# A change to a kernel

A Trainium2 kernel in Tile for eight cores. Each change is traced through the code before it is run; then its result is given, and at the end why.

## The inputs

From the reference program:

~~~python
kernel_name = 'mk_macaron_d1_jaxref_r4_55c593'
_drawn_inputs = setup_float32
def setup_float32(seed: int=0):
    np.random.seed(seed)
    _w = jnp.asarray
    def _L0_attn_setup():
        import jax, jax.numpy as jnp
        import numpy as np
        B, L, D = (4, 512, 512)
        E, N, DT, DC = (1024, 16, 128, 4)
        EPS = 1e-05
        key = jax.random.key(0)
        ks = jax.random.split(key, 12)
        s = lambda k, shape, scale: jax.random.normal(k, shape, jnp.float32) * scale
        return {'x': jax.random.normal(ks[0], (B, L, D), jnp.float32), 'norm_w': jnp.ones((D,), jnp.float32), 'W_skip': s(ks[1], (E, D), 0.02), 'W_in': s(ks[2], (E, D), 0.02), 'conv_w': s(ks[3], (E, 1, DC), 0.1), 'conv_b': jnp.zeros((E,), jnp.float32), 'Wd1': s(ks[4], (DT, E), 0.02), 'Wd2': s(ks[5], (E, DT), 0.02), 'bd2': jnp.zeros((E,), jnp.float32), 'WB': s(ks[6], (N, E), 0.02), 'WC': s(ks[7], (N, E), 0.02), 'A_log': s(ks[8], (E, N), 0.5), 'W_D': jnp.ones((E,), jnp.float32), 'W_out': s(ks[9], (D, E), 0.02)}
    _L0_attn_in = _L0_attn_setup()
    def _L0_ffn_setup():
        import jax, jax.numpy as jnp
        import numpy as np
        def _sparsify_2to4(h):
            B, S, I = h.shape
            g = h.reshape(B, S, I // 4, 4)
            a = jnp.abs(g)
            _, idx = jax.lax.top_k(a, 2)
            pos = jnp.arange(4)
            mask = (pos == idx[..., 0:1]) | (pos == idx[..., 1:2])
            return (g * mask.astype(g.dtype)).reshape(B, S, I)
        key = jax.random.key(0)
        k1, k2, k3, k4 = jax.random.split(key, 4)
        B, S, H, I = (4, 512, 512, 2048)
        x = jax.random.normal(k1, (B, S, H), dtype=jnp.float32)
        w_gate = jax.random.normal(k2, (H, I), dtype=jnp.float32) / np.sqrt(H)
        w_up = jax.random.normal(k3, (H, I), dtype=jnp.float32) / np.sqrt(H)
        w_down = jax.random.normal(k4, (I, H), dtype=jnp.float32) / np.sqrt(I)
        return {'x': x, 'w_gate': w_gate, 'w_up': w_up, 'w_down': w_down}
    _L0_ffn_in = _L0_ffn_setup()
    _d = {'L0_attn_x': _L0_attn_in['x'], 'L0_attn_norm_w': _L0_attn_in['norm_w'], 'L0_attn_W_skip': _L0_attn_in['W_skip'], 'L0_attn_W_in': _L0_attn_in['W_in'], 'L0_attn_conv_w': _L0_attn_in['conv_w'], 'L0_attn_conv_b': _L0_attn_in['conv_b'], 'L0_attn_Wd1': _L0_attn_in['Wd1'], 'L0_attn_Wd2': _L0_attn_in['Wd2'], 'L0_attn_bd2': _L0_attn_in['bd2'], 'L0_attn_WB': _L0_attn_in['WB'], 'L0_attn_WC': _L0_attn_in['WC'], 'L0_attn_A_log': _L0_attn_in['A_log'], 'L0_attn_W_D': _L0_attn_in['W_D'], 'L0_attn_W_out': _L0_attn_in['W_out'], 'L0_ffn_w_gate': _L0_ffn_in['w_gate'], 'L0_ffn_w_up': _L0_ffn_in['w_up'], 'L0_ffn_w_down': _L0_ffn_in['w_down']}
    _x0 = _d['L0_attn_x']
    _d['L0_attn_x'] = jax.random.normal(jax.random.fold_in(jax.random.key(0), 1), (8, 512, 512), dtype=_x0.dtype)
    del _x0
    return _d
def setup_float32(seed=0):
    import zlib
    import numpy as np
    out = dict(_drawn_inputs(seed))
    spreads = {'L0_attn_norm_w': (1.0, 0.2),
     'L0_attn_conv_b': (0.0, 0.1),
     'L0_attn_bd2': (0.0, 0.1),
     'L0_attn_W_D': (1.0, 0.2)}
    factors = {}
    for name, (base, spread) in spreads.items():
        noise = np.random.default_rng([zlib.crc32(name.encode()), seed]).standard_normal(out[name].shape)
        drawn = base * np.exp(spread * noise) if base else spread * noise
        out[name] = jnp.asarray(drawn.astype(out[name].dtype))
    for name, factor in factors.items():
        out[name] = (out[name] * factor).astype(out[name].dtype)
    return out
def setup_inputs():
    return {k: jnp.asarray(v).astype(jnp.bfloat16) for k, v in setup_float32(0).items()}
~~~

## The kernel

This version passes the check below. Parts that the changes do not touch are left out, as marked.

~~~python
import contextlib
import concourse.bass as bass
import concourse.tile as tile
from concourse import mybir
A = mybir.AluOpType
F = mybir.ActivationFunctionType
BF = mybir.dt.bfloat16
F32 = mybir.dt.float32
F16 = mybir.dt.float16
U16 = mybir.dt.uint16
ENG = mybir.EngineType
P = 128
L, D, I, E, N, DT = 512, 512, 2048, 1024, 16, 128
H = L // 2
ET = E // P
HS = 16.0
EPS = 1e-5
NG = 4
S = H + 2
RESET = 1e25
def input_shard_spec():
    return {"L0_attn_x": (("core_a", "core_b", "hbm"), None, None)}
def kernel(tc, ins, outs):
# ... lines 24 to 26 left out
    with (
        tc.sbuf_pool(name="const", bufs=1, reuse_waits="tile") as cp,
        tc.sbuf_pool(name="wts", bufs=1, reuse_waits="tile") as wp,
        tc.sbuf_pool(name="res", bufs=1, reuse_waits="tile") as rp,
        contextlib.ExitStack() as early,
        tc.psum_pool(name="psb", bufs=1) as pp,
        tc.tile_pool(name="scr", bufs=1, space=bass.MemoryType.DRAM) as dp,
        tc.manual_schedule(engines={ENG.PE, ENG.Activation, ENG.DVE, ENG.Pool, ENG.SP}),
    ):
        ep0 = early.enter_context(tc.sbuf_pool(name="early0", bufs=1, side="right", reuse_waits="tile"))
        x_sb = ep0.tile([P, 4, D], BF, name="x_sb")
        xr = x[0].rearrange("(m p two) d -> two m p d", two=2, p=P)
        for m in range(4):
            (nc.sync if m < 2 else nc.scalar).dma_start(out=x_sb[:, m, :], in_=xr[m // 2, m % 2])
        negA = cp.tile([P, ET, N], F32, name="negA")
        alog = cp.tile([P, ET, N], BF, name="alog")
        with nc.allow_non_contiguous_dma(reason="small parameter"):
            nc.scalar.dma_start(out=alog[:], in_=ins["L0_attn_A_log"].rearrange("(t p) n -> p t n", p=P))
        tiny = cp.tile([P, 4], F32, name="tiny")
# ... lines 46 to 48 left out
        ident = cp.tile([P, P], BF, name="ident")
        nc.gpsimd.memset(ident[:], 0.0)
        nc.gpsimd.affine_select(
            out=ident[:], in_=ident[:], compare_op=A.not_equal, fill=1.0, base=0,
            pattern=[[-1, P]], channel_multiplier=1,
        )
        mhalf = cp.tile([P, 1], F32, name="mhalf")
        nc.gpsimd.memset(mhalf[:], -0.5)
        ones16 = cp.tile([N, P], BF, name="ones16")
        nc.gpsimd.memset(ones16[:], 1.0)
        warm = cp.tile([P, 512], BF, name="warm")
        nc.vector.memset(warm[:], 0.0)
        wg = [(wp if g < 3 else ep0).tile([P, 4, 512], BF, name=f"wg{g}") for g in range(4)]
        wu = [(wp if g < 3 else ep0).tile([P, 4, 512], BF, name=f"wu{g}") for g in range(4)]
        wd = ep0.tile([P, 4, 4, D], BF, name="wd")
        wgr = ins["L0_ffn_w_gate"].rearrange("(p k) i -> p k i", k=4)
        wur = ins["L0_ffn_w_up"].rearrange("(p k) i -> p k i", k=4)
        for g in range(4):
            nc.sync.dma_start(out=wg[g][:], in_=wgr[:, :, g * 512 : (g + 1) * 512])
            nc.sync.dma_start(out=wu[g][:], in_=wur[:, :, g * 512 : (g + 1) * 512])
        praw = {}
        def params(name, shape, src):
            raw = cp.tile([P, *shape], BF, name=name + "_r")
            with nc.allow_non_contiguous_dma(reason="small parameter"):
                nc.sync.dma_start(out=raw[:], in_=src)
            t = cp.tile([P, *shape], F32, name=name)
            praw[name] = (t, raw)
            return t
# ... lines 77 to 84 left out
        WskT = ep0.tile([P, 4, E], BF, name="WskT")
        xT2 = ep0.tile([P, 4, L], BF, name="xT2")
        ep = early.enter_context(tc.sbuf_pool(name="early", bufs=1, side="right", reuse_waits="tile"))
        WinT = ep.tile([P, 4, E], BF, name="WinT")
        dgc = ep.tile([P, ET, 4, P], BF, name="dgc")
        WoT = wp.tile([P, ET, D], BF, name="WoT")
        Wd1T = ep.tile([P, ET, DT], BF, name="Wd1T")
        Wd2T = ep.tile([P, E], BF, name="Wd2T")
        WBCT = ep.tile([P, ET + 3, 2 * N], BF, name="WBCT")
        dgD = wp.tile([P, ET, P], BF, name="dgD")
        nc.gpsimd.memset(WBCT[:, ET:, :], 0.0)
        for k in range(4):
            nc.sync.dma_start_transpose(out=WinT[:, k, :], in_=ins["L0_attn_W_in"][:, k * P : (k + 1) * P])
# ... lines 98 to 107 left out
        x1 = rp.tile([P, 4, D], F32, name="x1")
        PT = {}
        for i in range(2):
            PT[6 + i] = pp.tile([P, 512], F32, name=f"B{i}")
        def wides(pool, pre, n):
            for i in range(n):
                PT[f"w{i}"] = pool.tile([P, 4, H], F32, name=f"{pre}w{i}")
        def banks(pool, pre, ids):
            for i in ids:
                PT[i] = pool.tile([P, 512], F32, name=f"{pre}b{i}")
        def wide(i):
            return PT[f"w{i}"][:]
        def bank(i):
            return PT[i][:]
        def ln_stats(src, sp, m, eps):
            mv = sp.tile([P, 2], F32, name="mv", tag="mv", bufs=4)
            r = sp.tile([P, 1], F32, name="r", tag="r", bufs=4)
            ve = sp.tile([P, 1], F32, name="ve", tag="ve", bufs=4)
            st = sp.tile([P, 6], F32, name="st", tag="st", bufs=4)
            nc.vector.bn_stats(st[:], src[:, m, :])
            nc.vector.bn_aggr(mv[:], st[:])
            nc.gpsimd.tensor_scalar(ve[:], mv[:, 1:2], eps, None, A.add)
            nc.gpsimd.tensor_tensor(r[:], ve[:], mhalf[:], op=A.pow)
            return mv, r
        def ln_apply(src, dst, m, mvr):
            mv, r = mvr
            nc.vector.tensor_scalar(dst[:, m, :], src[:, m, :], mv[:, 0:1], r[:], A.subtract, A.mult)
        def pe_transpose(xln, b, m, strided):
            pt = bank(b).bitcast(BF)[:, 0 : 4 * P].rearrange("p (k c) -> p k c", k=4)
            for k in range(4):
                src = xln[:, m, k::4] if strided else xln[:, m, k * P : (k + 1) * P]
                nc.tensor.transpose(pt[:, k, :], src, ident[:])
            return pt
        def evac(pt, xT, m):
            nc.vector.tensor_copy(xT[:, :, m * P : (m + 1) * P], pt)
        rot = [0]
        def gu_mm(xT, g, c0, w, o=0):
            pts = []
            for w_ in (wg, wu):
                i = rot[0] % 3
                rot[0] += 1
                pt = wide(i)[:, :, o : o + w]
                for kk in range(4):
                    for k in range(4):
                        nc.tensor.matmul(
                            pt[:, kk, :], w_[g][:, k, kk::4],
                            xT[:, k, c0 : c0 + w], start=k == 0, stop=k == 3, skip_group_check=True,
                        )
                pts.append(pt)
            return pts
        def gu_post(fp, pts, hs, g, c0, w, fast):
            pg, pu = pts
            def tl(name, n, dt):
                return fp.tile([P, n, H], dt, name=name, tag=name, bufs=2)[:, :, 0:w]
            s = tl("s", 4, BF)
            nc.scalar.activation(s, pg, F.Silu)
            uv = tl("uv", 4, F16)
            nc.scalar.activation(uv, pu, F.Copy, scale=1.0 / HS)
            h = tl("h", 4, F16)
            nc.vector.tensor_tensor(h, uv, s, op=A.mult)
            key = tl("key", 4, U16)
            for kk in range(4):
                nc.vector.tensor_scalar(
                    key[:, kk, :], h[:, kk, :].bitcast(U16), 0x7FFC, 3 - kk, A.bitwise_and, A.bitwise_or
                )
            mx = tl("mx", 2, U16)
            mn = tl("mn", 2, U16)
            nc.vector.tensor_tensor(mx, key[:, 0:2, :], key[:, 2:4, :], op=A.max)
            nc.vector.tensor_tensor(mn, key[:, 0:2, :], key[:, 2:4, :], op=A.min)
            ta = tl("ta", 1, U16)
            tb = tl("tb", 1, U16)
            nc.vector.tensor_tensor(ta, mx[:, 0:1, :], mx[:, 1:2, :], op=A.min)
            nc.vector.tensor_tensor(tb, mn[:, 0:1, :], mn[:, 1:2, :], op=A.max)
            nc.vector.tensor_tensor(ta, ta, tb, op=A.max)
            mask = tl("mask", 4, F16)
            nc.vector.tensor_tensor(mask, key, ta.to_broadcast([P, 4, w]), op=A.is_ge)
            (nc.vector if fast else nc.gpsimd).tensor_tensor(hs[g][:, :, c0 : c0 + w], h, mask, op=A.mult)
        def gu(fp, xT, hs, g, c0, w, fast=False):
            gu_post(fp, gu_mm(xT, g, c0, w), hs, g, c0, w, fast)
        def down_mm(wd, hs, m, b, gs):
            po = bank(b)
            for g in gs:
                for kk in range(4):
                    nc.tensor.matmul(
                        po, hs[g][:, kk, m * P : (m + 1) * P], wd[:, g, kk, :],
                        start=g == 0 and kk == 0, stop=g == 3 and kk == 3, skip_group_check=True,
                    )
            return po
        ALL = range(4)
        f1ps = contextlib.ExitStack()
        with tc.sbuf_pool(name="f1", bufs=1, reuse_waits="tile") as fp:
            p6 = f1ps.enter_context(tc.psum_pool(name="psf1", bufs=1, reuse_waits="tile"))
            wides(p6, "f", 3)
            for i in range(14):
                nc.tensor.matmul(bank(6), warm[:, 0:P], warm[:], start=True, stop=True)
            xln = fp.tile([P, 4, D], BF, name="xln")
            xT = fp.tile([P, 4, L], BF, name="xT")
            hs = [fp.tile([P, 4, L], F16, name=f"hs{g}") for g in range(4)]
            def ln_half(hf):
                ms = (2 * hf, 2 * hf + 1)
                mvs = [ln_stats(x_sb, fp, m, EPS) for m in ms]
                for m, mvr in zip(ms, mvs):
                    ln_apply(x_sb, xln, m, mvr)
            def tr_half(hf):
                for m in (2 * hf, 2 * hf + 1):
                    evac(pe_transpose(xln, 6 + (m + 1) % 2, m, True), xT, m)
            ln_half(0)
            tr_half(0)
            pts0 = gu_mm(xT, 0, 0, H)
            ln_half(1)
            tr_half(1)
            nc.vector.tensor_scalar(negA[:], negA[:], -1.0, -1e-22, A.mult, A.min)
            def mk_dgc(t):
                nc.gpsimd.tensor_tensor(
                    dgc[:, t], ident[:].unsqueeze(1).to_broadcast([P, 4, P]),
                    praw["convw"][1][:, t, :].unsqueeze(2).to_broadcast([P, 4, P]), op=A.mult,
                )
            for g in ALL:
                pts = gu_mm(xT, g, 0, H) if g else pts0
                if g == 2:
                    for t, raw in praw.values():
                        nc.gpsimd.tensor_copy(t[:], raw[:])
                    nc.gpsimd.tensor_scalar(normw[:], normw[:], (1.0 + EPS) ** -0.5, None, A.mult)
                if g >= 2:
                    for t in range(2 * (g - 2), 2 * (g - 1)):
                        mk_dgc(t)
                gu_post(fp, pts, hs, g, 0, H, False)
            for g in ALL:
                pts = gu_mm(xT, g, H, H)
                if g < 3:
                    for t in range(4 + g, 5 + g if g < 2 else 8):
                        mk_dgc(t)
                for W in (WinT, WskT):
                    nc.vector.tensor_scalar(W[:, g, :], W[:, g, :], normw[:, g : g + 1], None, A.mult)
                gu_post(fp, pts, hs, g, H, H, g == 3)
            xln2 = fp.tile([P, 4, D], BF, name="xln2")
            E2 = EPS * EPS / (1.0 + EPS)
            def evac_x1(m, po):
                nc.vector.scalar_tensor_tensor(x1[:, m, :], po, 0.5 * HS, x_sb[:, m, :], A.mult, A.add)
            po = [None] * 4
# ... lines 248 to 257 left out
            def proj(t, cs):
                for k in range(4):
                    nc.tensor.matmul(
                        bank(2 + t % 4)[:, cs], WinT[:, k, t * P : (t + 1) * P], xT2[:, k, cs],
                        start=k == 0, stop=k == 3, skip_group_check=True,
                    )
# ... lines 264 to 281 left out
            nc.gpsimd.tensor_tensor(
                dgD[:], ident[:].unsqueeze(1).to_broadcast([P, ET, P]),
                praw["wD"][1][:].unsqueeze(2).to_broadcast([P, ET, P]), op=A.mult,
            )
        with tc.sbuf_pool(name="mam", bufs=1, reuse_waits="tile") as mp:
            u = mp.tile([P, ET, L], BF, name="u")
            gt = mp.tile([P, ET, L], BF, name="gt")
            dgB = mp.tile([P, 2, N, P], BF, name="dgB")
            dgC = mp.tile([P, 2, 2, N, P], BF, name="dgC")
            dgE = mp.tile([P, 2, N - NG, P], BF, name="dgE")
            Bbc = mp.tile([P, NG, H], BF, name="Bbc")
            Cbc = mp.tile([P, NG, 2, H], BF, name="Cbc")
            cbb = mp.tile([P, H], BF, name="cbb")
            dl = mp.tile([P, ET, 3, S], BF, name="dl")
            du = mp.tile([P, ET, L], BF, name="du")
            bt = mp.tile([P, 6, 2 * N, 2], BF, name="bt")
            nc.gpsimd.memset(dl[:, :, 0, H:], 0.0)
            nc.gpsimd.memset(dl[:, :, 2, 1:2], RESET)
            dut, vt = {}, {}
            C2 = mp.tile([N, H], BF, name="C2")
            cbs = mp.tile([N, H], BF, name="cbs")
            def diags(dst, src, n):
                nc.vector.tensor_tensor(
                    dst.rearrange("p n (c w) -> p n c w", w=2),
                    ident[:].rearrange("p (c w) -> p c w", w=2).unsqueeze(1).to_broadcast([P, n, P // 2, 2]),
                    src.unsqueeze(2).to_broadcast([P, n, P // 2, 2]), op=A.mult,
                )
            def mk_dgB(n0, n):
                for lb in range(2):
                    diags(dgB[:, lb, n0 : n0 + n, :], bt[:, 2 + lb, n0 : n0 + n, :], n)
            def pool_dgC(a_, lb):
                for n0 in range(0, N, NG):
                    nc.gpsimd.tensor_tensor(
                        dgC[:, a_, lb, n0 : n0 + NG, :], ident[:].unsqueeze(1).to_broadcast([P, NG, P]),
                        bt[:, (2 if a_ else 4) + lb, N + n0 : N + n0 + NG, 0:1].to_broadcast([P, NG, P]), op=A.mult,
                    )
            def mk_dgE(lb):
                diags(dgE[:, lb], bt[:, lb, NG:N, :], N - NG)
            def mk_dgC(a_, lb):
                diags(dgC[:, a_, lb], bt[:, (2 if a_ else 4) + lb, N:, :], N)
            def s_tr(t):
                dut[t] = mp.tile([P, 2, P], BF, name="duT", tag="duT", bufs=3)
                nc.sync.dma_start_transpose(out=dut[t][:], in_=du[:, t, H:])
            def s_v(t):
                vt[t] = mp.tile([P, H], BF, name="v", tag="v", bufs=2)
                nc.gpsimd.tensor_tensor(vt[t][:], du[:, t, 0:H], cbb[:], op=A.mult)
            with tc.sbuf_pool(name="m1", bufs=1, reuse_waits="tile") as sp:
                p1 = bank(0)
                pBCw = bank(1)
                pBC = pBCw[0 : 2 * N, :]
                ups = {}
                def conv(t):
                    up = ups[t]
                    last = t == ET - 1
                    pc = bank(6 + t % 2).rearrange("p (a k) -> p a k", a=2)
                    taps = [(0, 2, 1, 1), (0, 0, 1, 0), (1, 2, 0, 2), (1, 0, 0, 1)]
                    if last:
                        for c in (3, 1):
                            nc.tensor.matmul(
                                pc, dgc[:, t, c, :], up[:, :, (c + 1) // 2 : (c + 1) // 2 + H],
                                start=c == 3, stop=False, skip_group_check=True,
                            )
                    for i, (oh, c, ih, off) in enumerate(taps):
                        nc.tensor.matmul(
                            pc[:, oh, :], dgc[:, t, c, :], up[:, ih, off : off + H],
                            start=i == 0 and not last, stop=i == len(taps) - 1, skip_group_check=True,
                        )
                    src = pc
                    if not last:
                        src = sp.tile([P, 2, H], F32, name="cu", tag="cu", bufs=2)[:]
                        nc.vector.scalar_tensor_tensor(src, up[:, :, 2:], convw[:, t, 3:4], pc, A.mult, A.add)
                        nc.vector.scalar_tensor_tensor(src, up[:, :, 1 : 1 + H], convw[:, t, 1:2], src, A.mult, A.add)
                    nc.scalar.activation(
                        u[:, t, :].rearrange("p (a k) -> p a k", a=2), src, F.Silu, bias=convb[:, t : t + 1]
                    )
                def acc(t):
                    st, sp_ = t == 0, t == ET - 1
                    nc.tensor.matmul(p1, Wd1T[:, t, :], u[:, t, :], start=st, stop=sp_, skip_group_check=True)
                    nc.tensor.matmul(pBCw, WBCT[:, t : t + 4, :].rearrange("p t n -> p (t n)"), u[:, t, :], start=st, stop=sp_, skip_group_check=True)
                for t in range(ET + 3):
                    if t < ET:
# ... lines 363 to 365 left out
                        up = sp.tile([P, 2, H + 2], BF, name="up", tag="up", bufs=4)
# ... lines 367 to 373 left out
                BC = sp.tile([2 * N, L], BF, name="BC")
                d1 = sp.tile([P, L], BF, name="d1")
# ... lines 376 to 378 left out
                scr = dp.tile([2 * N, L], BF, name="scr")
                nc.sync.dma_start(out=scr[:], in_=BC[:])
                nc.sync.dma_start(out=C2[:], in_=scr[N:, 0:H])
                def ld_B(dst, n0):
                    nc.sync.dma_start(out=dst, in_=scr[n0 : n0 + NG, 0:H].unsqueeze(0).to_broadcast([P, NG, H]))
                ld_B(Bbc[:], 0)
                def ld_C(dst, n0):
                    for a_, c0 in ((1, H), (0, 1)):
                        nc.sync.dma_start(
                            out=dst[:, :, a_, :],
                            in_=scr[N + n0 : N + n0 + NG, c0 : c0 + H].unsqueeze(0).to_broadcast([P, NG, H]),
                        )
                ld_C(Cbc, N - NG)
                def sbank(t):
                    return 2 + t % 4 if t < 6 else t
                def skip_mm(i):
                    t, k = i // 4, i % 4
                    nc.tensor.matmul(
                        bank(sbank(t)), WskT[:, k, t * P : (t + 1) * P], xT2[:, k, :],
                        start=k == 0, stop=k == 3, skip_group_check=True,
                    )
                    if k == 3 and t < 6:
                        nc.vector.tensor_copy(gt[:, t, :], bank(sbank(t)))
                def dview(t):
                    flat = dl[:, t].rearrange("p a s -> p (a s)")
                    return flat[:, 0 : 2 * (S + 1)].rearrange("p (a s) -> p a s", s=S + 1)[:, :, 0:H]
                def delta(t):
                    pd = bank(6 + t % 2)
                    nc.tensor.matmul(pd, Wd2T[:, t * P : (t + 1) * P], d1[:], start=True, stop=True, skip_group_check=True)
                    nc.scalar.activation(
                        dview(t), pd.rearrange("p (a k) -> p a k", a=2), F.Softplus, bias=bd2[:, t : t + 1]
                    )
                def dsum(t):
                    nc.gpsimd.tensor_tensor(dl[:, t, 2, 2 : H + 1], dl[:, t, 0, 1:H], dl[:, t, 1, 2 : H + 1], op=A.add)
                def dmul(t):
                    (nc.gpsimd if 1 <= t < 5 else nc.vector).tensor_tensor(
                        du[:, t, :].rearrange("p (a k) -> p a k", a=2), dview(t),
                        u[:, t, :].rearrange("p (a k) -> p a k", a=2), op=A.mult,
                    )
                def skips(n):
                    pos[0] = min(4 * ET, pos[0] + n)
                    for i in range(pos[0] - n, pos[0]):
                        skip_mm(i)
                pos = [0]
                skips(3)
                for t in range(ET):
                    delta(t)
                    if t == 0:
                        ptb = bank(1).bitcast(BF)[:, 0 : 12 * N].rearrange("p (a n) -> p a n", a=6)
                        for lb in range(6):
                            c0 = lb * P if lb < 4 else 1 + (lb - 4) * P
                            nc.tensor.transpose(ptb[:, lb, :], BC[:, c0 : c0 + P], ident[0 : 2 * N, 0 : 2 * N])
                        nc.vector.tensor_copy(bt[:], ptb.unsqueeze(3).to_broadcast([P, 6, 2 * N, 2]))
                        dsum(0)
                        dmul(0)
                        s_tr(0)
                    skips(1)
                    if t == 1:
                        mk_dgB(0, 4)
                        mk_dgC(1, 0)
                    if t == 4:
                        nc.vector.tensor_tensor(cbs[:], BC[0:N, 0:H], C2[:], op=A.mult)
                    if 1 <= t < 5:
                        dmul(t)
                mk_dgE(0)
                skips(6)
                nc.tensor.matmul(bank(1)[:, 0:H], ones16[:], cbs[:], start=True, stop=True, skip_group_check=True)
                nc.vector.tensor_copy(cbb[:], bank(1)[:, 0:H])
                mk_dgB(4, 12)
                skips(4)
# ... lines 449 to 451 left out
            with (
                tc.sbuf_pool(name="m3z", bufs=1, side="right", reuse_waits="tile") as zp,
                tc.sbuf_pool(name="m3", bufs=1, side="right", reuse_waits="tile") as sp,
            ):
                pyps = contextlib.ExitStack()
# ... lines 457 to 460 left out
                GPT = N // NG
                G = ET * GPT
                at, bet, qt, pbt_, hwt, hTt, pyt, tht = ({} for _ in range(8))
                def s_exp(g):
                    t, n0 = g // GPT, (g % GPT) * NG
                    a = at[g] = sp.tile([P, 3, NG, H], F16, name="a", tag="a", bufs=5)
                    rows = 2 if prod(g) else 3
                    for j in range(NG):
                        nc.scalar.activation(
                            a[:, 0:rows, j, :], dl[:, t, 0:rows, 1 : H + 1], F.Exp, scale=negA[:, t, n0 + j : n0 + j + 1]
                        )
                def prod(g):
                    return g >= GPT and g % GPT == 2
                def rpath(g):
                    return g >= GPT and g % GPT != 0
                def s_prod(g):
                    a = at[g]
                    nc.gpsimd.memset(a[:, 2, :, 0:1], 0.0)
                    nc.gpsimd.tensor_tensor(a[:, 2, :, 1:H], a[:, 0, :, 0 : H - 1], a[:, 1, :, 1:H], op=A.mult)
                def s_be(g):
                    t, ng = g // GPT, g % GPT
                    b = bet[g] = sp.tile([P, NG, H], BF, name="be", tag="be", bufs=2)
                    nc.gpsimd.tensor_tensor(
                        b[:], (bb[ng] if g < GPT and ng else Bbc)[:],
                        du[:, t, 0:H].unsqueeze(1).to_broadcast([P, NG, H]), op=A.mult,
                    )
                def s_py(t):
                    py = pyt[t] = bank(t % 2)
                    nc.tensor.matmul(py, dgD[:, t, :], u[:, t, :], start=True, stop=False, skip_group_check=True)
                    nc.tensor.matmul(py[:, 0:H], ident[:], vt[t][:], start=False, stop=False, skip_group_check=True)
                def s_q(g):
                    t, n0 = g // GPT, (g % GPT) * NG
                    q = qt[g] = sp.tile([P, NG, H], BF, name="q", tag="q", bufs=2)
                    if rpath(g):
                        nc.vector.tensor_tensor(
                            q[:], at[g][:, 1], du[:, t, 0:H].unsqueeze(1).to_broadcast([P, NG, H]), op=A.mult
                        )
                        rT = qt[g] = sp.tile([P, NG, 2, P], BF, name="rT", tag="rT", bufs=4)
                        nc.sync.dma_start_transpose(
                            out=rT[:].rearrange("p n b e -> p (n b) e"), in_=q[:].rearrange("p n k -> p (n k)")
                        )
                    else:
                        nc.vector.tensor_tensor(q[:], at[g][:, 1], bet[g][:], op=A.mult)
                def s_pb(g):
                    t, n0 = g // GPT, (g % GPT) * NG
                    q = qt[g]
                    pb = pbt_[g] = wide(g % 2)
                    for j in range(0, NG, 2):
                        for lb in range(2):
                            nc.tensor.matmul(
                                pb[:, j : j + 2, lb * P : (lb + 1) * P], dut[t][:, lb, :],
                                dgB[:, lb, n0 + j : n0 + j + 2, :], start=lb == 0, stop=False, skip_group_check=True,
                            )
                    if rpath(g):
                        for j in range(NG):
                            for lb in range(2):
                                nc.tensor.matmul(
                                    pb[:, j, lb * P : (lb + 1) * P], q[:, j, lb, :], dgE[:, lb, n0 + j - NG, :],
                                    start=False, stop=True, skip_group_check=True,
                                )
                        return
                    for j in range(0, NG, 2):
                        nc.tensor.matmul(pb[:, j : j + 2, :], ident[:], q[:, j : j + 2, :], start=False, stop=True, skip_group_check=True)
                def s_scan(g):
                    t, n0 = g // GPT, (g % GPT) * NG
                    a = at[g]
                    hw = hwt[g] = zp.tile([P, 2, NG, H], BF, name="hw", tag="hw", bufs=4)
                    nc.vector.tensor_tensor_scan(
                        hw[:, 1].rearrange("p n k -> p (n k)"), a[:, 2].rearrange("p n k -> p (n k)"),
                        pbt_[g].rearrange("p n k -> p (n k)"), 0.0, A.mult, A.add,
                    )
                def w_pool(g):
                    return 1 <= g < G - 2 and (g < 6 or g % GPT != 3)
                def s_w(g, eng):
                    if g == G - 2:
                        s_hT(g - 1)
                    hTt[g] = zp.tile([P, 2, NG, 2, P], BF, name="hT", tag="hT", bufs=5)
                    eng.tensor_tensor(hwt[g][:, 0], at[g][:, 0], hwt[g][:, 1], op=A.mult)
                    if g >= GZ:
                        for a_ in (1, 0):
                            (nc.vector if g == G - 1 else nc.gpsimd).tensor_tensor(
                                hTt[g][:, a_].rearrange("p n b e -> p n (b e)"), hwt[g][:, a_],
                                (Cbc if g == G - 1 else cb2[0])[:, :, a_, :], op=A.mult,
                            )
                def s_hT(g, a_=None):
                    dst, src = hTt[g], hwt[g]
                    if a_ is None:
                        nc.sync.dma_start_transpose(
                            out=dst[:].rearrange("p a n b e -> p (a n b) e"), in_=src[:].rearrange("p a n k -> p (a n k)")
                        )
                    else:
                        nc.sync.dma_start_transpose(
                            out=dst[:, a_].rearrange("p n b e -> p (n b) e"), in_=src[:, a_].rearrange("p n k -> p (n k)")
                        )
                def s_acc(g):
                    fin = g % GPT == GPT - 1
                    t, n0 = g // GPT, (g % GPT) * NG
                    py, hT = pyt[t], hTt[g]
                    for a_ in (1, 0):
                        for j in range(NG):
                            last = fin and j == NG - 1 and a_ == 0
                            if g >= GZ:
                                z = hT[:, a_, j].rearrange("p b e -> p (b e)")
                                c0, w = (H, H) if a_ else (1, H - 1)
                                nc.tensor.matmul(
                                    py[:, c0 : c0 + w], ident[:], z[:, 0:w], start=False, stop=last, skip_group_check=True
                                )
                                continue
                            for lb in range(2):
                                c0 = H + lb * P if a_ else 1 + lb * P
                                w = P - 1 if not a_ and lb else P
                                nc.tensor.matmul(
                                    py[:, c0 : c0 + w], hT[:, a_, j, lb, :], dgC[:, a_, lb, n0 + j, 0:w],
                                    start=False, stop=last and lb == 1, skip_group_check=True,
                                )
                def s_tanh(t):
                    th = tht[t] = sp.tile([P, L], BF, name="th", tag="th", bufs=2)
                    nc.scalar.activation(th[:], gt[:, t, :], F.Tanh, scale=0.5)
                def s_out(t):
                    for hf in range(2) if t == ET - 1 else range(1):
                        cs = slice(hf * H, (hf + 1) * H) if t == ET - 1 else slice(0, L)
                        th = tht[t][:, cs]
                        nc.vector.scalar_tensor_tensor(th, th, 1.0, pyt[t][:, cs], A.add, A.mult)
                        nc.vector.tensor_tensor(gt[:, t, cs], th, gt[:, t, cs], op=A.mult)
                OB = (6, 7, 4, 5)
                def outproj(m, ts):
                    for t in ts:
                        nc.tensor.matmul(
                            bank(OB[m]), gt[:, t, m * P : (m + 1) * P], WoT[:, t, :],
                            start=t == 0, stop=t == ET - 1, skip_group_check=True,
                        )
                def ok(g):
                    return 0 <= g < G
                LAG = 4
                QS = 3
                GZ = G - 2
                cb2 = []
                accd = [0]
                def accs(upto):
                    while accd[0] <= upto:
                        g = accd[0]
                        s_acc(g)
                        if g % GPT == GPT - 1:
                            outs_due.append(g // GPT)
                        accd[0] += 1
                def keep_warm(n):
                    for _ in range(n):
                        nc.tensor.matmul(wide(0)[:, 0:2, :], warm[:, 0:P], warm[:], start=True, stop=True, skip_group_check=True)
                def leads(i):
                    if i < 2:
                        return (i + 1,)
                    if i < 4:
                        return (2 * i - 1, 2 * i)
                    return (i + 3,)
                outs_due = []
                done = []
                for i in range(-3, G):
                    if ok(i + 4) and i > -3:
                        s_exp(i + 4)
                    if i == -3:
                        s_exp(0)
                        bb = {}
                        for ng in range(1, GPT):
                            bb[ng] = sp.tile([P, NG, H], BF, name="bb", tag="rT", bufs=4)
                            ld_B(bb[ng][:], ng * NG)
                        s_be(0)
                        s_be(1)
                        s_v(0)
                        dsum(1)
                        s_be(2)
                        s_exp(1)
                    elif i == -2:
                        s_be(3)
                    elif i == -1:
                        s_q(0)
                        s_pb(0)
                        s_tr(1)
                    elif ok(i + 4) and not rpath(i + 4):
                        s_be(i + 4)
                    if i >= QS and ok(i + 1):
                        s_pb(i + 1)
                    if ok(i):
                        s_scan(i)
                        for g in leads(i):
                            if ok(g):
                                s_q(g)
                        if i < QS:
                            s_pb(i + 1)
                        if not w_pool(i):
                            s_w(i, nc.vector)
                        if w_pool(i):
                            s_w(i, nc.gpsimd)
                        for g in leads(i):
                            if ok(g) and prod(g):
                                s_prod(g)
                        if i == G - 4:
                            spare = sp.tile([P, 3, NG, H], F16, name="a", tag="a", bufs=5)
                            cb2.append(spare[:, 0:2].rearrange("p r n k -> p n r k").bitcast(BF))
                            ld_C(cb2[0], N - 2 * NG)
                        if ok(i - 1) and i < G - 2:
                            s_hT(i - 1)
                        if i % GPT == 1 and 2 + i // GPT < ET:
                            dsum(2 + i // GPT)
                        if i % GPT == 3 and 5 <= 3 + i // GPT < ET:
                            dmul(3 + i // GPT)
                        if i < 3:
                            mk_dgC(*((0, 0), (1, 1), (0, 1))[i])
                        if 2 <= i < 4:
                            nc.vector.tensor_copy(gt[:, 4 + i, :], bank(4 + i))
                        if i == 3:
                            mk_dgE(1)
                        if i % GPT == GPT - 2:
                            s_tanh(i // GPT)
                    if i > 0 and ok(i + 4) and (i + 4) % GPT == 0:
                        s_tr((i + 4) // GPT)
                    if ok(i + 2) and i + 2 > 0 and (i + 2) % GPT == 0:
                        s_v((i + 2) // GPT)
                    due, outs_due[:] = list(outs_due), []
                    for t in due:
                        s_out(t)
                    if i == G - 1:
                        keep_warm(4)
                    accs(i - LAG + (i >= G - 2))
                    if i >= 0 and i % GPT == 1:
                        s_py(i // GPT)
                    for t in done:
                        outproj(0, [t])
# ... lines 688 to 707 left out
        with (
            tc.sbuf_pool(name="gath", bufs=1, reuse_waits="tile") as gp,
            tc.sbuf_pool(name="f2", bufs=1, reuse_waits="tile") as fp,
        ):
            mine = gp.tile([P, 4, D], BF, name="mine")
            pieces = [(0, 0, D), (1, 0, D), (2, 0, D), (3, 0, D // 2), (3, D // 2, D)]
            every = [gp.tile([P, 8, c1 - c0], BF, name=f"every{j}") for j, (m, c0, c1) in enumerate(pieces)]
            for w_, wr, nm in ((wg, wgr, "wg3b"), (wu, wur, "wu3b")):
                w_[3] = fp.tile([P, 4, 512], BF, name=nm)
                nc.sync.dma_start(out=w_[3][:], in_=wr[:, :, 3 * 512 :])
            wd2 = fp.tile([P, 4, 4, D], BF, name="wd2")
            for g in range(4):
                nc.sync.dma_start(out=wd2[:, g, :, :], in_=wdr[g])
            xln = fp.tile([P, 4, D], BF, name="xlnb")
            xT = fp.tile([P, 4, L], BF, name="xTb")
            hs = [fp.tile([P, 4, L], F16, name=f"hsb{g}") for g in range(4)]
            mvs = {}
            def x1_add(m):
                nc.vector.scalar_tensor_tensor(x1[:, m, :], bank(OB[m]), 0.5, x1[:, m, :], A.mult, A.add)
# ... lines 727 to 739 left out
            with tc.collective(replica_groups=[list(range(8))], shared_outs=[e[:] for e in every], sems=5) as cc:
                orr = out.rearrange("r (m p two) d -> two m p r d", two=2, p=P)
                def finish(m, po):
                    for j, (m_, c0, c1) in enumerate(pieces):
                        if m_ != m:
                            continue
                        nc.vector.scalar_tensor_tensor(
                            mine[:, m, c0:c1], po[:, c0:c1], 0.5 * HS, x1[:, m, c0:c1], A.mult, A.add
                        )
                        inc = cc.remote_dma_broadcast_einops(
                            every[j][:], mine[:, m, c0:c1], remote_sem=cc.sems[j], repeat="R p f -> S p R f"
                        )
                        cc.wait_inc(cc.sems[j], inc, acquire=[every[j][:]])
                        nc.sync.dma_start(out=orr[m // 2, m % 2][:, :, c0:c1], in_=every[j][:])
                def gate_up(g, w_, i, c0, w, o):
                    pt = wide(i)[:, :, o : o + w]
                    for kk in range(4):
                        for k in range(4):
                            nc.tensor.matmul(
                                pt[:, kk, :], w_[g][:, k, kk::4], xT[:, k, c0 : c0 + w],
                                start=k == 0, stop=k == 3, skip_group_check=True,
                            )
                gate_up(0, wg, 0, 0, P, 0)
                nc.scalar.copy(xT[:, :, P : 2 * P], pe_transpose(xln, 7, 1, True))
                gate_up(0, wu, 1, 0, P, 0)
                gate_up(0, wg, 0, P, P, P)
                gate_up(0, wu, 1, P, P, P)
                pts0 = [wide(0), wide(1)]
                for m in range(2, 4):
                    mvs[m] = ln_stats(x1, fp, m, EPS)
                for m in range(2, 4):
                    ln_apply(x1, xln, m, mvs[m])
                gate_up(1, wg, 2, 0, H, 0)
                evac(pe_transpose(xln, 6, 2, True), xT, 2)
                evac(pe_transpose(xln, 7, 3, True), xT, 3)
                gu_post(fp, pts0, hs, 0, 0, H, False)
                gate_up(1, wu, 0, 0, H, 0)
                pts1 = [wide(2), wide(0)]
                rot[0] = 1
                for g in range(1, 4):
                    gu_post(fp, pts1 if g == 1 else gu_mm(xT, g, 0, H), hs, g, 0, H, False)
                for g in ALL:
                    gu(fp, xT, hs, g, H, P, fast=True)
                    if g >= 2:
                        finish(g - 2, down_mm(wd2, hs, g - 2, 6 + g % 2, ALL))
                for g in ALL:
                    pts = gu_mm(xT, g, H + P, P)
                    if g == 2:
                        finish(2, po)
                    gu_post(fp, pts, hs, g, H + P, P, True)
                    if g == 1:
                        po = down_mm(wd2, hs, 2, 6, ALL)
                down_mm(wd2, hs, 3, 7, range(3))
                finish(3, down_mm(wd2, hs, 3, 7, [3]))
            f2ps.close()
~~~

## The check

Each version is built for the chip and then run in the instruction-level simulator with its race detector on. The run must end, and the outputs must be finite and agree with the reference within bounds. A version can fail by a data race, a semaphore race, a deadlock, NaN or inf, wrong values, a read of memory that it has not written, or a refusal by the build. The simulator fills memory that was never written with NaN and refuses most reads of bytes that still belong to an earlier tile. Tile gives a tile its slot at its first write; tiles of one tag take their slots in the order in which the code first writes them, while other ready work may be reordered; a deadlock over slots is found when the kernel is built.

## Change 1, to the kernel above

~~~diff
--- before.py
+++ after.py
@@ -56,8 +56,6 @@
         nc.gpsimd.memset(mhalf[:], -0.5)
         ones16 = cp.tile([N, P], BF, name="ones16")
         nc.gpsimd.memset(ones16[:], 1.0)
-        warm = cp.tile([P, 512], BF, name="warm")
-        nc.vector.memset(warm[:], 0.0)
         wg = [(wp if g < 3 else ep0).tile([P, 4, 512], BF, name=f"wg{g}") for g in range(4)]
         wu = [(wp if g < 3 else ep0).tile([P, 4, 512], BF, name=f"wu{g}") for g in range(4)]
         wd = ep0.tile([P, 4, 4, D], BF, name="wd")
@@ -198,7 +196,9 @@
         with tc.sbuf_pool(name="f1", bufs=1, reuse_waits="tile") as fp:
             p6 = f1ps.enter_context(tc.psum_pool(name="psf1", bufs=1, reuse_waits="tile"))
             wides(p6, "f", 3)
-            for i in range(14):
+            warm = fp.tile([P, 512], BF, name="warm")
+            nc.vector.memset(warm[:], 0.0)
+            for i in range(10):
                 nc.tensor.matmul(bank(6), warm[:, 0:P], warm[:], start=True, stop=True)
             xln = fp.tile([P, 4, D], BF, name="xln")
             xT = fp.tile([P, 4, L], BF, name="xT")
@@ -320,7 +320,7 @@
             def mk_dgC(a_, lb):
                 diags(dgC[:, a_, lb], bt[:, (2 if a_ else 4) + lb, N:, :], N)
             def s_tr(t):
-                dut[t] = mp.tile([P, 2, P], BF, name="duT", tag="duT", bufs=3)
+                dut[t] = mp.tile([P, 2, P], BF, name="duT", tag="duT", bufs=7)
                 nc.sync.dma_start_transpose(out=dut[t][:], in_=du[:, t, H:])
             def s_v(t):
                 vt[t] = mp.tile([P, H], BF, name="v", tag="v", bufs=2)
@@ -411,7 +411,7 @@
                 def dsum(t):
                     nc.gpsimd.tensor_tensor(dl[:, t, 2, 2 : H + 1], dl[:, t, 0, 1:H], dl[:, t, 1, 2 : H + 1], op=A.add)
                 def dmul(t):
-                    (nc.gpsimd if 1 <= t < 5 else nc.vector).tensor_tensor(
+                    (nc.gpsimd if t else nc.vector).tensor_tensor(
                         du[:, t, :].rearrange("p (a k) -> p a k", a=2), dview(t),
                         u[:, t, :].rearrange("p (a k) -> p a k", a=2), op=A.mult,
                     )
@@ -532,15 +532,12 @@
                 def w_pool(g):
                     return 1 <= g < G - 2 and (g < 6 or g % GPT != 3)
                 def s_w(g, eng):
-                    if g == G - 2:
-                        s_hT(g - 1)
                     hTt[g] = zp.tile([P, 2, NG, 2, P], BF, name="hT", tag="hT", bufs=5)
                     eng.tensor_tensor(hwt[g][:, 0], at[g][:, 0], hwt[g][:, 1], op=A.mult)
                     if g >= GZ:
                         for a_ in (1, 0):
-                            (nc.vector if g == G - 1 else nc.gpsimd).tensor_tensor(
-                                hTt[g][:, a_].rearrange("p n b e -> p n (b e)"), hwt[g][:, a_],
-                                (Cbc if g == G - 1 else cb2[0])[:, :, a_, :], op=A.mult,
+                            nc.vector.tensor_tensor(
+                                hTt[g][:, a_].rearrange("p n b e -> p n (b e)"), hwt[g][:, a_], Cbc[:, :, a_, :], op=A.mult
                             )
                 def s_hT(g, a_=None):
                     dst, src = hTt[g], hwt[g]
@@ -574,7 +571,7 @@
                                     start=False, stop=last and lb == 1, skip_group_check=True,
                                 )
                 def s_tanh(t):
-                    th = tht[t] = sp.tile([P, L], BF, name="th", tag="th", bufs=2)
+                    th = tht[t] = sp.tile([P, L], BF, name="th", tag="th", bufs=1)
                     nc.scalar.activation(th[:], gt[:, t, :], F.Tanh, scale=0.5)
                 def s_out(t):
                     for hf in range(2) if t == ET - 1 else range(1):
@@ -593,8 +590,7 @@
                     return 0 <= g < G
                 LAG = 4
                 QS = 3
-                GZ = G - 2
-                cb2 = []
+                GZ = G - 1
                 accd = [0]
                 def accs(upto):
                     while accd[0] <= upto:
@@ -605,7 +601,7 @@
                         accd[0] += 1
                 def keep_warm(n):
                     for _ in range(n):
-                        nc.tensor.matmul(wide(0)[:, 0:2, :], warm[:, 0:P], warm[:], start=True, stop=True, skip_group_check=True)
+                        nc.tensor.matmul(wide(0)[:, 0:2, :], ident[:], WoT[:, 0, :], start=True, stop=True, skip_group_check=True)
                 def leads(i):
                     if i < 2:
                         return (i + 1,)
@@ -628,13 +624,17 @@
                         s_v(0)
                         dsum(1)
                         s_be(2)
+                        dmul(5)
                         s_exp(1)
                     elif i == -2:
                         s_be(3)
+                        dmul(6)
+                        dmul(7)
                     elif i == -1:
                         s_q(0)
                         s_pb(0)
-                        s_tr(1)
+                        for t in range(1, ET - 1):
+                            s_tr(t)
                     elif ok(i + 4) and not rpath(i + 4):
                         s_be(i + 4)
                     if i >= QS and ok(i + 1):
@@ -653,16 +653,13 @@
                         for g in leads(i):
                             if ok(g) and prod(g):
                                 s_prod(g)
-                        if i == G - 4:
-                            spare = sp.tile([P, 3, NG, H], F16, name="a", tag="a", bufs=5)
-                            cb2.append(spare[:, 0:2].rearrange("p r n k -> p n r k").bitcast(BF))
-                            ld_C(cb2[0], N - 2 * NG)
                         if ok(i - 1) and i < G - 2:
                             s_hT(i - 1)
+                        if i == G - 2:
+                            s_hT(i - 1)
+                            s_hT(i)
                         if i % GPT == 1 and 2 + i // GPT < ET:
                             dsum(2 + i // GPT)
-                        if i % GPT == 3 and 5 <= 3 + i // GPT < ET:
-                            dmul(3 + i // GPT)
                         if i < 3:
                             mk_dgC(*((0, 0), (1, 1), (0, 1))[i])
                         if 2 <= i < 4:
@@ -671,8 +668,8 @@
                             mk_dgE(1)
                         if i % GPT == GPT - 2:
                             s_tanh(i // GPT)
-                    if i > 0 and ok(i + 4) and (i + 4) % GPT == 0:
-                        s_tr((i + 4) // GPT)
+                    if i == (ET - 3) * GPT:
+                        s_tr(ET - 1)
                     if ok(i + 2) and i + 2 > 0 and (i + 2) % GPT == 0:
                         s_v((i + 2) // GPT)
                     due, outs_due[:] = list(outs_due), []
@@ -786,9 +783,16 @@
                     pts = gu_mm(xT, g, H + P, P)
                     if g == 2:
                         finish(2, po)
-                    gu_post(fp, pts, hs, g, H + P, P, True)
+                    gu_post(fp, pts, hs, g, H + P, P, g == 3)
                     if g == 1:
                         po = down_mm(wd2, hs, 2, 6, ALL)
                 down_mm(wd2, hs, 3, 7, range(3))
-                finish(3, down_mm(wd2, hs, 3, 7, [3]))
+                po = bank(7)
+                for c0 in (0, D // 2):
+                    for kk in range(4):
+                        nc.tensor.matmul(
+                            po[:, c0 : c0 + D // 2], hs[3][:, kk, 3 * P :], wd2[:, 3, kk, c0 : c0 + D // 2],
+                            start=False, stop=kk == 3, skip_group_check=True,
+                        )
+                finish(3, po)
             f2ps.close()
~~~

### Trace

1. Hunks in order (ET=8, GPT=4, G=32, H=256).
- a: `warm` leaves pool `cp`.
- b: `warm` is allocated and zeroed in pool `f1`; 10 warm-up matmuls on bank 6.
- c: tag `duT` goes from 3 to 7 slots.
- d: `dmul` runs on GpSimd for every t>0.
- e: `s_w` loses `s_hT(g-1)`; the direct path uses DVE and `Cbc` only.
- f: tag `th` goes from 2 slots to 1.
- g: `GZ`=31; `cb2` removed.
- h: `keep_warm` reads `ident` and `WoT[:,0,:]`, writes `wide(0)`.
- i: `dmul(5)` at i=-3, `dmul(6)`, `dmul(7)` at i=-2, `s_tr(1..6)` at i=-1.
- j: `spare` and `ld_C(cb2)` removed; `s_hT(29)`, `s_hT(30)` at i=30; in-loop `dmul` removed.
- k: `s_tr(7)` at i=20.
- l: `fast` false for g<3 in the last loop; last down-projection split in two column halves on bank 7.

2. Hunks a, b, h. The memset in `f1` writes `warm` before the 10 matmuls read it. The only later printed reader was `keep_warm`, now rewritten. `ident[:]` is [128,128] bf16, `WoT[:,0,:]` is [128,512] bf16, output `wide(0)[:,0:2,:]` is 2×256 fp32, one bank. The load of `WoT` is in lines left out; `outproj(0,[t])` reads the same tile. At i=31 `wide(0)` last held pb(30), read by `s_scan(30)` at i=30; pb(31) is in `wide(1)`. Lines 688 to 707 are left out and could name `warm`; no guess is made. Shapes and banks hold.

3. Hunks d, i: inputs of `dmul(5..7)`. `dview(t)` is written by `delta(t)` for t=0..7 in the `m1` block, `u` by `conv`. All operands are SBUF, legal on GpSimd. `du[:,5..6,H:]` is written at i=-3 and -2, before `s_tr(5)`, `s_tr(6)` at i=-1; `du[:,7]` before `s_tr(7)` at i=20. `dview` covers flat columns 0..255 and 259..514; `dsum` writes row 2 from column 518, so no overlap arises.

4. Hunks c, i, k: `duT` slots. Tiles 0..6 fill 7 slots. Tile 7 at i=20 needs one release: tile 0 is last read by `s_pb(3)` at i=2. Its first reader is `s_pb(28)` at i=27. Growth is 4×512 B = 2 KiB in `mam`; `warm` returns 1 KiB, `th` returns 1 KiB. The total cannot be formed. The six transposes sit on the SP queue behind `ld_B` loads and wait on Pool `dmul`, whose inputs are older.

5. Hunks e, g, j: group 30 now takes the transpose path. `s_w(30)`: `w_pool(30)` is false, so DVE writes `hwt[30][:,0]` only. `s_hT` covers g=0..28 at i=1..29, then 29 and 30 at i=30. `s_acc(30)` reads `dgC[:,a_,lb,8..11]`, written by `mk_dgC` for all N. Group 31 has n0=12 and `ld_C(Cbc, N - NG)` loads rows 12..15, the matching states. Tag `hT`, 5 slots: hT(29) at i=30 needs hT(24) released; `accs(i - LAG + (i >= G - 2))` reaches 24 at i=28 and 25 at i=29, so hT(30) finds hT(25) read. hT(31), written by DVE at i=31, needs hT(26), read by `accs(27)` at i=30. First writes follow the order 29, 30, 31. These slots close.

6. Hunk f: when is each `th` tile written? `if i % GPT == GPT - 2: s_tanh(i // GPT)` fires at i=2, 6, 10, ..., 30 for t=0..7, each an Activation instruction allocating a new `th`.

7. When is each `th` tile last used? `s_out(t)` reads and rewrites `tht[t]` on DVE. `accs` appends t to `outs_due` when g%4==3. For t=0, g=3 needs i-4≥3, so i=7. `due` is taken before `accs` within a trip, so `s_out(0)` is issued at i=8. For a middle tile, t=3: g=15 at i=19, `s_out(3)` at i=20, while `s_tanh(4)` is at i=18. For t=6: `accs(27)` at i=30, `s_out(6)` at i=31, `s_tanh(7)` at i=30. In every case `s_tanh(t+1)` comes before `s_out(t)` in the code. Two tiles are live at once: th(0) from i=2 to 8, th(1) from i=6. With 2 slots, th(2) at i=10 found th(0) released at i=8, which agrees with the old constant.

8. With one slot, `s_tanh(1)` at i=6 cannot write until `s_out(0)` of i=8 has finished. Does `s_out(0)` depend on anything behind `s_tanh(1)` on the Activation queue? The kernel runs under `tc.manual_schedule` with Activation and DVE named, and the Trainium skill, PSUM — Partial Sum Buffer, states that ScalarE and VectorE queues are strict FIFO. Behind `s_tanh(1)` come `s_exp(11)` at i=7 and `s_exp(12)` at i=8, since `s_exp(i+4)` opens each trip. On DVE, trip i=8 issues `s_scan(8)`, then `s_q(g)` for `leads(8)` = (11,), and only afterwards `s_out(0)`. `s_q(11)`: `rpath(11)` is true, so it reads `at[11][:, 1]`, written by `s_exp(11)`.

9. The chain in code order: `s_tanh(1)` waits for the `th` slot, held until `s_out(0)`; `s_out(0)` stands behind `s_q(11)` on DVE; `s_q(11)` waits for `s_exp(11)`; `s_exp(11)` stands behind `s_tanh(1)` on Activation. That is a closed cycle if queues keep the written order. The pure data needs of `s_out(0)` are th(0), `py` after `s_acc(3)` and `gt[:,0]`, none behind `s_tanh(1)`. So a scheduler free to reorder ready work could delay `s_tanh(1)` past `s_exp(11)` and break it. The line names all five engines, and the passing code's slot counts (2 for `th`, 5 for `hT`) match written order exactly. Lines 449 to 451 and 457 to 460 lie before the loop and cannot release a tile allocated inside it.

10. Hunk l, `fast`: `h`, `mask` and `hs` are SBUF fp16, so the GpSimd multiply is legal. `down_mm(wd2, hs, 3, 7, range(3))` reads `hs[0..2][:, kk, 384:512]`, written by those multiplies; Tile orders them.

11. Hunk l, split matmuls. g=0, kk=0 has `start=True` over all 512 columns of bank 7, clearing the bits and setting them by its write. The eight new matmuls have `start=False`, columns 0..255 then 256..511, lhsT `hs[3][:, kk, 384:512]` [128,128], rhs [128,256]. No second start clears the bank, so both halves accumulate. `finish(3, po)` reads both pieces after all eight matmuls in code order. The sum equals the old one.

12. Weighing. Steps 2 to 5, 10 and 11 close on printed lines. The one fault is the single `th` slot: `s_tanh(1)` at i=6 needs a release that comes at i=8, through a DVE queue that itself waits on `s_exp(11)` behind the tanh. It recurs for every t. A space refusal is possible but the net growth is near zero. If the builder reorders despite the manual schedule, the version would pass. The forecast is a deadlock over the `th` slot, found when the kernel is built.

Verdict before the run: it deadlocks (chance of passing: 17 in 100).

### Result

The version deadlocked.

~~~text
concourse.bass_interp.DeadlockException: Deadlock detected!
Tile th_1460 (needed by I-1461, InstActivation from kernel.py::575) is waiting for a slot of tag 'th' (without tag= or offset=, a tile's tag is its name) of pool 'm3' (bufs=1); all of that tag's slots are held by th_1315.
If the tiles on a line above must be live at the same time, raise bufs= for their tag or give some of them another tag.
Core 0, ins I-1481, InstActivation from kernel.py::469 deadlocked waiting for instruction I-1461, InstActivation from kernel.py::575 to start in instruction I-1481
Core 0, ins I-1482, InstActivation from kernel.py::469 deadlocked waiting for instruction I-1481, InstActivation from kernel.py::469 to start in instruction I-1482
Core 0, ins I-1483, InstActivation from kernel.py::469 deadlocked waiting for instruction I-1482, InstActivation from kernel.py::469 to start in instruction I-1483
Core 0, ins I-1521, InstActivation from kernel.py::469 deadlocked waiting 
~~~

## Trying a fix

Steps 8 and 9 found it: line 575 is `s_tanh`, `th_1460` is th(1), `th_1315` is th(0), and the 469 lines are `s_exp`, waiting behind I-1461. The last line is cut. With `bufs=1`, each tanh must follow the previous `s_out`; moving it adds no space.

~~~diff
--- before.py
+++ after.py
@@ -667,6 +667,6 @@
                         if i == 3:
                             mk_dgE(1)
-                        if i % GPT == GPT - 2:
-                            s_tanh(i // GPT)
+                        if i == GPT - 2:
+                            s_tanh(0)
                     if i == (ET - 3) * GPT:
                         s_tr(ET - 1)
@@ -676,4 +676,6 @@
                     for t in due:
                         s_out(t)
+                        if t + 1 < ET:
+                            s_tanh(t + 1)
                     if i == G - 1:
                         keep_warm(4)
~~~

`s_tanh(1)` now follows `s_exp(12)` and `s_out(0)` at i=8, so `s_q(11)` no longer waits behind it. The pattern repeats to `s_tanh(7)` at i=31, after `s_out(6)`. Each tanh still precedes its own `s_out`; the last one likely stands in the left-out lines. Slots and space stay as built. The main risk is a hidden fault in the SP or Pool order of the early `duT` work, or in the changed tail; the printed order shows none. Chance of passing: 82 in 100.

The patched version passed the check.

The run confirms that moving the tanh activations cures the deadlock with one `th` slot, and that the rest of the change passes with seven `duT` slots; it was not run on a chip. The single slot, which the patch keeps, already forces `s_tanh(t + 1)` to run after `s_out(t)`; the patch puts it there in the written order too, and `s_tanh(7)` now comes at i=31. The forecast's placing of the last `s_out` was a guess at left-out lines, marked likely.

## Why change 1 failed

Tiles of one tag that are live together each need a slot. Where a queue keeps its written order, a write that waits for a slot holds all that follows it, so the slot's last use must not need any of that later work. Before the change two slots protected these lines: for t up to 5, tile t is released at i=4t+8 and tile t+2 is first written at i=4t+10.

On a chip. The build stops while the instructions are being ordered, so no program exists and nothing reaches a chip.

The trace in hindsight. Steps 7 to 9 decided it. Step 12 is false where it says that the fault recurs for every t: the cycle does not. `s_tanh(7)` at i=30 waits for `s_out(6)` at i=31, but the last `s_exp` is issued at i=27, so nothing that `s_out(6)` waits for stands behind that tanh. The cycle holds for `s_tanh(1)` to `s_tanh(6)`. The doubt in steps 9 and 12, whether the builder would move later Activation work ahead of `s_tanh(1)` under `manual_schedule`, is settled by the chain of waits in the message. Step 9's argument from the slot counts was an inference, which the message confirms. Step 2 rested on left-out lines for the load of `WoT` and for later uses of `warm`, and step 4 left the space total open, so step 12 also says too much where it has steps 2 to 5 close on printed lines. The patched version keeps those lines and all slot counts and passes, so neither was a fault.

To carry over. When a change lowers `bufs` for a tag in a manually scheduled, software-pipelined loop, list for each tile the trip of its first write and the trip of its last use. With `bufs` slots, where the last uses of a tag's tiles finish in the order of their first writes, tile t + `bufs` takes the slot of tile t. If its first write is issued before the last use of tile t, check whether that last use waits on anything queued behind the blocked write.
